# A change to a kernel

A Trainium2 kernel in raw Bass. Each change is traced through the code before it is run; then its result is given, and at the end why.

## The inputs

From the reference program:

~~~python
kernel_name = 'mk_adaln_d1_jaxref_r8_da27e5'
~~~

The reference program's inputs, by name, type and shape:

~~~text
L0_attn_x: float32 [32, 256, 128]
L0_attn_in_proj_w: float32 [256, 128]
L0_attn_in_proj_b: float32 [256]
L0_attn_conv_w: float32 [128, 1, 4]
L0_attn_conv_b: float32 [128]
L0_attn_A_log: float32 [128, 32]
L0_attn_B_w: float32 [32, 128]
L0_attn_B_b: float32 [32]
L0_attn_C_w: float32 [32, 128]
L0_attn_C_b: float32 [32]
L0_attn_dt_w: float32 [128, 128]
L0_attn_dt_b: float32 [128]
L0_attn_out_w: float32 [128, 128]
L0_attn_out_b: float32 [128]
L0_attn_ln_g: float32 [128]
L0_attn_ln_beta: float32 [128]
L0_ffn_Wg: float32 [128, 8]
L0_ffn_Wu: float32 [8, 128, 256]
L0_ffn_Wd: float32 [8, 256, 128]
L0_ffn_W1: float32 [128, 256]
L0_ffn_W2: float32 [256, 128]
L0_c: float32 [32, 128]
L0_wmod: float32 [128, 768]
~~~

## The kernel

This version passes the check below. Parts that the changes do not touch are left out, as marked.

~~~python
from contextlib import ExitStack
import numpy as np
import concourse.bass as bass
from concourse import mybir
F32 = mybir.dt.float32
BF16 = mybir.dt.bfloat16
U32 = mybir.dt.uint32
ALU = mybir.AluOpType
ACT = mybir.ActivationFunctionType
NB, L, D, N, K = 32, 256, 128, 32, 4
F, E, MOD = 256, 8, 6
P = 128
T = 16
TOK = T * NB
NT = TOK // P
SPT = P // NB
CH = L // T
BQ = P // N
BG = NB // BQ
HT = T // 2
COLS = P // NB
FT = F // P
EX = E + 1
ROWS = 32
HALVES = 2
HG = BG // HALVES
HBUF = 2
BATCHES, PER = 4, 4
TILES = (2 * TOK - E) // P + E
SIZES = [min(PER, TILES - m * PER) for m in range(BATCHES)]
SLOTS = TILES * P
SHARED = BATCHES
TAKES = 2
FAR = 1.0e9
CLIP, EPS = 10.0, 1e-5
DT_MIN, DT_MAX, DT_IN_MAX = 0.001, 0.2, 20.0
GATE_MIN = 0.25
UPS = [(2, SHARED), (8, 0), (9, 1), (12, 2), (13, 3)]
DECAYS_AT = [(0, 1, 0, 0, 4), (1, 1, 0, 4, 12), (2, 1, 0, 12, 14), (4, 1, 0, 14, 19), (5, 1, 0, 19, 23), (6, 1, 0, 23, N),
             (7, 0, 1, 0, 6), (8, 0, 1, 6, 10), (10, 0, 1, 10, 15), (11, 0, 1, 15, 22), (12, 0, 1, 22, 26), (14, 0, 1, 26, N)]
EXP_TABLE_AT = (4, 10, 14)
WORK = [
# ... lines 43 to 59 left out
STAGES = ("norm", "prep", "scan", "post", "ffn", "moe")
LAG = {"norm": -2, "prep": -1, "scan": 0, "post": 1, "ffn": 2, "moe": 3}
USES = {s: sum(u[2] == s for u in WORK) for s in STAGES}
ROUNDS = range(-2, CH)
TAIL = ("down3", "turn_y", "proj", "turn2", "logits")
DENSE = (CH - 2, CH - 1)
ORDER = [(q, e) for q in DENSE for e in range(EX)]
def active(stage, c):
    return 0 <= c - LAG[stage] < CH
def work_before(c):
    return sum(USES[s] * min(max(c - LAG[s], 0), CH) for s in STAGES)
def work_count(name, c):
    if c == CH:
        return work_before(CH) + 1 + TAIL.index(name)
    n = 0
    for _, _, stage, use in WORK:
        n += active(stage, c)
        if use == name:
            return work_before(c) + n
    raise KeyError(name)
def up_place(m, c):
    return len(UPS) * (c - LAG["ffn"]) + [batch for _, batch in UPS].index(m)
def up_of(n):
    return UPS[n % len(UPS)][1], n // len(UPS) + LAG["ffn"]
def down_round(m, c):
    return c + (m == 3)
def weights_loaded(m, q):
    return 16 * (sum(SIZES[m % 2::2]) * q + sum(SIZES[m % 2:m + 1:2]))
def macros(body):
    for c in ROUNDS:
        body(c)
def adaln_block(nc, x, in_w, in_b, conv_w, conv_b, a_log, b_w, b_b, c_w, c_b, dt_w, dt_b, out_w, out_b,
                ln_g, ln_beta, wg, w_ffn, c_t, wmod, out, slots_in, slots_out):
    ctx = ExitStack()
    with ctx:
        def sb(name, shape, dt=F32):
            return ctx.enter_context(nc.sbuf_tensor(name, shape, dt))
        def ps(name, shape):
            return ctx.enter_context(nc.psum_tensor(name, shape, F32))
        def sem(name):
            return ctx.enter_context(nc.semaphore(name))
# ... lines 101 to 124 left out
        scale_b = sb("scale_b", [P, 1, D])
        gate_b = sb("gate_b", [P, 1, D])
        b_b_row = sb("b_b_row", [P, N])
        row_mask = sb("row_mask", [P, ROWS])
# ... lines 129 to 190 left out
        shares = sb("shares", [P, 2, TAKES, NT])
        xg = sb("xg", [P, 2, PER, D])
        xg_t = sb("xg_t", [P, PER * P])
        yo = sb("yo", [P, 2, PER, D])
        yg = sb("yg", [P, TAKES, NT, D])
        base = sb("base", [P, 2, NT, D])
        hid = sb("hid", [P, HBUF, FT, TOK])
        w_dense = decay[:, 0:E * (F + FT * D) // (N * BQ), :, :].rearrange("p g n b -> p (g n b)")\
            .rearrange("p (e f) -> p e f", e=E)
        pick = counts[:, 0:TAKES * NT, :].rearrange("p (i j) e -> p i j e", i=TAKES)
        cw = starts[:, 0:NT, :]
        wmod_sb = hid[:, 0, :, :].rearrange("p f t -> p (f t)")[:, 0:MOD * D]
        gate_t = hid[:, 1, 0, :].rearrange("p (i d) -> p i d", i=4)
        scan_ps = ps("scan_ps", [P, BG // 2, 4 * D])
        y_ps = ps("y_ps", [P, NT, D])
        up_ps = [ps(f"up_ps{f}", [P, TOK]) for f in range(FT)]
# ... lines 207 to 278 left out
        dense_gelu = [sem(f"dense_gelu{f}") for f in range(FT)]
        dense_full = sem("dense_full")
        dense_read = sem("dense_read")
        pick_step = sem("pick_step")
        last_step = sem("last_step")
        base_step = sem("base_step")
        final_step = sem("final_step")
        stored = sem("stored")
        block = ctx.enter_context(nc.Block())
        params = [(in_w_sb[:, :], in_w), (in_b_sb[:, :], in_b), (conv_w_sb[:, :], conv_w), (conv_b_sb[:, :], conv_b),
# ... lines 289 to 291 left out
                  (cond[:, :], c_t), (wmod_sb[:, :], wmod)]
        x_steps = x.rearrange("b (c j t) d -> c t b j d", c=CH, t=SPT)
        out_steps = out.rearrange("b (c j t) d -> c t b j d", c=CH, t=SPT)
        LOADS = 16 * (SPT + 1)
        MOVES = 16 * SPT
        GATHERS = 16 * TAKES * NT
        def rows(t):
            return slice(t * NB, (t + 1) * NB)
        def dense_bank(n, f):
            return up_ps[f][:, :] if n % 2 == 0 else scan_ps[:, 2 + f, :]
        def at_step(k):
            return [u[1:] for u in WORK if u[0] == k]
        @block.sync
        def _(sp):
            def load_x(q):
                for t in range(SPT):
                    sp.dma_start(x_in[rows(t), 0:NT, :], x_steps[q, t]).then_inc(x_loaded, 16)
                ahead = min(q + 1, CH - 1) if isinstance(q, int) else q + 1
                sp.dma_start(x_in[rows(0), NT, :], x_steps[ahead, 0][:, 0, :]).then_inc(x_loaded, 16)
            for i, (dst, src) in enumerate(params):
                if i % 2 == 0:
# ... lines 313 to 317 left out
            for dst in slots_in:
                for m in range(0, TILES, 2 * PER):
                    n = min(2 * PER, TILES - m)
                    sp.dma_start(dst[m * P:(m + n) * P, :].rearrange("(u p) d -> p u d", p=P),
                                 xg[:, :, :, :].rearrange("p s u d -> p (s u) d")[:, 0:n, :]).then_inc(zeroed, 16)
            def find_experts(q, m):
                return [sp.value_load(expert[0:1, q % 2, s:s + 1], min_val=0, max_val=E - 1)
                        for s in range(m * PER, m * PER + SIZES[m])]
            def load_weights(m, q, experts):
                if m < 2 and q >= 1:
                    sp.wait_ge(work_full, work_count(f"down{m + 2}", q + 1 + m))
                if m >= 2:
                    sp.wait_ge(work_full, work_count(f"down{m - 2}", q + 2))
                for u in range(SIZES[m]):
                    sp.dma_start(w_batch[:, m % 2, u, :],
                                 w_ffn[bass.ds(experts[m * PER + u] + 1, 1)].rearrange("o p f -> (o p) f"))\
                      .then_inc(w_loaded[m % 2], 16)
            def load_slots(m, q):
                if m < 2 and q >= 1:
                    sp.wait_ge(work_full, work_count(f"turnx{m + 2}", q + 1))
                if m >= 2:
                    sp.wait_ge(work_full, work_count(f"turnx{m - 2}", q + 2))
                sp.dma_start(xg[:, m % 2, 0:SIZES[m], :],
                             slots_in[q % 2][m * PER * P:(m * PER + SIZES[m]) * P, :].rearrange("(u p) d -> p u d", p=P))\
                  .then_inc(xg_loaded[m % 2], 16)
            def store_slots(m, q):
                sp.wait_ge(work_read, work_count(f"down{m}", down_round(m, q + 2)))
                if m < 2 and q >= 2:
                    sp.wait_ge(gathered, GATHERS * (q - 1))
                sp.dma_start(slots_out[q % 2][m * PER * P:(m * PER + SIZES[m]) * P, :].rearrange("(u p) d -> p u d", p=P),
                             yo[:, m % 2, 0:SIZES[m], :]).then_inc(yo_stored[m % 2], 16)
            def store_out(q):
                for t in range(SPT):
                    sp.dma_start(out_steps[q, t], base[rows(t), q % 2, :, :]).then_inc(stored, 16)
            def body(c):
                norm, prep, scan, post, ffn, moe = (active(s, c) for s in STAGES)
                if moe:
                    store_slots(2, c - 3)
                    store_slots(3, c - 3)
                if ffn:
                    q = c - 2
                    sp.wait_ge(expert_done, q + 1)
                    experts = find_experts(q, 0)
                    load_weights(0, q, experts)
                    experts += find_experts(q, 1)
                    sp.wait_ge(scattered, GATHERS * (q + 1))
                    load_slots(0, q)
                    load_slots(1, q)
                    load_weights(1, q, experts)
                    experts += find_experts(q, 2) + find_experts(q, 3)
                    load_slots(2, q)
                    load_slots(3, q)
                    load_weights(2, q, experts)
                    load_weights(3, q, experts)
                if scan:
                    if c >= 1:
                        sp.wait_ge(x2_step, 3 * c)
                    for t in range(SPT):
                        sp.dma_start(x_res[rows(t), :, :], x_steps[c, t]).then_inc(x_res_loaded, 16)
                if ffn:
                    store_slots(0, c - 2)
                    store_slots(1, c - 2)
                if c == CH - 1:
                    sp.wait_ge(decay_turned, HALVES * (T * c + SPT))
                    for e in range(E):
                        sp.dma_start(w_dense[:, e, :], w_ffn[e + 1]).then_inc(dense_in, 16)
                if 0 < c + 3 < CH:
                    sp.wait_ge(xn_done, (NT + 1) * (c + 3))
                    load_x(c + 3)
                if moe:
                    q = c - 3
                    sp.wait_ge(final_step, 2 * (q + 1))
                    store_out(q)
            macros(body)
            q = CH - 3
            store_slots(2, q)
            store_slots(3, q)
            sp.wait_ge(final_step, 2 * (q + 1))
            store_out(q)
            sp.wait_ge(stored, MOVES * (q + 1))
            sp.wait_ge(final_step, 2 * (q + 2))
            store_out(q + 1)
            sp.wait_ge(last_step, 2)
            store_out(q + 2)
            sp.wait_ge(stored, MOVES * CH)
        CONSTS = 3 + 1 + 3
        CLIPPED = 3 + 1 + 5 + E + 2 + E * PER + TILES + 1
        SCALED = CLIPPED + 3
        @block.gpsimd
        def _(pool):
            nc.gpsimd.memset(ident[:, :], 0.0).then_inc(ident_set, 1)
            nc.gpsimd.memset(row_mask[:, :], 0.0).then_inc(ident_set, 1)
            pool.wait_ge(ident_set, 2)
            nc.gpsimd.affine_select(out=ident[:, :], in_=ident[:, :], compare_op=ALU.not_equal, fill=1.0, base=0,
                                    pattern=[[-1, P]], channel_multiplier=1).then_inc(diag_set, 1)
            for i in range(P // ROWS):
                pool.wait_ge(diag_set, i + 1)
                nc.gpsimd.affine_select(out=row_mask[:, :], in_=row_mask[:, :], compare_op=ALU.not_equal, fill=1.0,
                                        base=-i * ROWS, pattern=[[-1, ROWS]], channel_multiplier=1).then_inc(diag_set, 1)
            pool.wait_ge(diag_set, P // ROWS + 1)
            nc.gpsimd.memset(ones[:, :], 1.0).then_inc(ident_set, 1)
            pool.wait_ge(ident_set, 3)
            nc.gpsimd.affine_select(out=tri[:, :], in_=ones[:, :], compare_op=ALU.is_gt, fill=0.0, base=0,
                                    pattern=[[1, P]], channel_multiplier=-1).then_inc(diag_set, 1)
            pool.wait_ge(set_up, CONSTS)
            def settle():
                pool.wait_ge(started, 1)
            def inverse_root(var, ve, rstd, n, mv_done, ve_done, rstd_done, q, per):
                pool.wait_ge(mv_done, per * (q + 1))
                nc.gpsimd.tensor_tensor(ve[:, :], var, eps_t[:, 0:1].broadcast_to([P, n]), ALU.add).then_inc(ve_done, 1)
                pool.wait_ge(ve_done, q + 1)
                nc.gpsimd.tensor_tensor(rstd[:, :], ve[:, :], minus_half[:, 0:1].broadcast_to([P, n]),
                                        ALU.pow).then_inc(rstd_done, 1)
            def b_tile(half, i, q):
                if i == 0:
                    pool.wait_ge(b_kept, q + 1)
                    if q >= 1:
                        pool.wait_ge(added, HALVES * (T * (q - 1) + HT * (half + 1)))
                j = 2 * half + i
                last = nc.gpsimd.tensor_tensor(
                    b_rows[:, j, :, :, :],
                    b_tok[:, j, :].unsqueeze(1).unsqueeze(3).broadcast_to([P, ROWS // BQ, N, BQ]),
                    row_mask[:, :].rearrange("p (a b) -> p a b", b=BQ).unsqueeze(2).broadcast_to([P, ROWS // BQ, N, BQ]),
                    ALU.mult)
                if i == 1:
                    last.then_inc(rows_done[half], 1)
            def make_dtx(q):
                pool.wait_ge(dt_done, q + 1)
                if q >= 1:
                    pool.wait_ge(work_full, work_count("dtx1", q - 1))
                nc.gpsimd.tensor_tensor(dtx[:, :], dt[:, q % 2, :], xs[:, :], ALU.mult).then_inc(dtx_done, 1)
            def gather(q, i, tiles=range(NT)):
                for j in tiles:
                    nc.gpsimd.indirect_dma_start(
                        yg[:, i, j, :], None, slots_out[q % 2][:, :],
                        bass.IndirectOffsetOnAxis(ap=place[:, q % 2, i * NT + j:i * NT + j + 1], axis=0))\
                      .then_inc(gathered, 16)
            def body(c):
                norm, prep, scan, post, ffn, moe = (active(s, c) for s in STAGES)
                later = not isinstance(c, int)
                for k in range(T):
                    if k == 0 and scan:
                        b_tile(1, 0, c)
                        b_tile(1, 1, c)
                    if k == 1 and prep and c >= 0:
                        q = c + 1
                        pool.wait_ge(work_read, work_count("xc", c))
                        if later or q >= 1:
                            pool.wait_ge(xs_done, q)
                        n = (K + K) * q
                        for tap in range(K):
                            dst = cv if tap == 0 else scratch
                            if tap == 1 and q >= 1:
                                pool.wait_ge(dt_done, q)
# ... lines 472 to 524 left out
                    if k == 9 and ffn:
                        q = c - 2
                        pool.wait_ge(x2_step, 3 * (q + 1))
                        pool.wait_ge(base_step, 2 * q + 1)
                        nc.gpsimd.tensor_tensor(base[:, q % 2, :, :], base[:, q % 2, :, :], x2[:, :, :],
                                                ALU.add).then_inc(base_step, 1)
                    if k == 10:
# ... lines 532 to 575 left out
                    if k == 15 and moe:
                        q = c - 3
                        pool.wait_ge(weighed, q + 1)
                        pool.wait_ge(base_step, 2 * (q + 1))
                        nc.gpsimd.tensor_tensor(yg[:, 0, :, :], yg[:, 0, :, :], gate_b[:, :, :].broadcast_to([P, NT, D]),
                                                ALU.mult).then_inc(final_step, 1)
                        pool.wait_ge(final_step, 2 * q + 1)
                        nc.gpsimd.tensor_tensor(base[:, q % 2, :, :], base[:, q % 2, :, :], yg[:, 0, :, :],
                                                ALU.add).then_inc(final_step, 1)
            macros(body)
# ... lines 586 to 591 left out
            pool.wait_ge(base_step, 2 * (q - 1) + 1)
            nc.gpsimd.tensor_tensor(base[:, (q - 1) % 2, :, :], base[:, (q - 1) % 2, :, :], x2[:, :, :],
                                    ALU.add).then_inc(base_step, 1)
            inverse_root(mv2[:, :, 1], ve2, rstd2, NT, mv2_done, ve2_done, rstd2_done, q, NT)
# ... lines 596 to 615 left out
            pool.wait_ge(base_step, 2 * (q - 1))
            nc.gpsimd.tensor_tensor(yg[:, 0, :, :], yg[:, 0, :, :], gate_b[:, :, :].broadcast_to([P, NT, D]),
                                    ALU.mult).then_inc(final_step, 1)
            pool.wait_ge(final_step, 2 * (q - 2) + 1)
            nc.gpsimd.tensor_tensor(base[:, (q - 2) % 2, :, :], base[:, (q - 2) % 2, :, :], yg[:, 0, :, :],
                                    ALU.add).then_inc(final_step, 1)
            pool.wait_ge(dense_read, EX)
            nc.gpsimd.tensor_tensor(xg[:, 0, :, :], xg[:, 0, :, :], gate_b[:, :, :].broadcast_to([P, NT, D]),
                                    ALU.mult).then_inc(final_step, 1)
            pool.wait_ge(final_step, 2 * (q - 1) + 1)
            nc.gpsimd.tensor_tensor(base[:, (q - 1) % 2, :, :], base[:, (q - 1) % 2, :, :], xg[:, 0, :, :],
                                    ALU.add).then_inc(final_step, 1)
            pool.wait_ge(x2_step, 3 * (q + 1))
            pool.wait_ge(base_step, 2 * q + 1)
            nc.gpsimd.tensor_tensor(base[:, q % 2, :, :], base[:, q % 2, :, :], x2[:, :, :],
                                    ALU.add).then_inc(base_step, 1)
        @block.scalar
        def _(act):
# ... lines 634 to 641 left out
            def settle():
                act.wait_ge(started, 1)
            def exp_table():
                act.preload_act_table_set("natural_log_exp_and_others")
            def full(name, c):
                act.wait_ge(work_full, work_count(name, c))
            def decays(half, q, n0, n1):
                if n0 == 0:
                    act.wait_ge(dt_done, q + 1)
                    if not isinstance(q, int) or q >= 1:
                        act.wait_ge(decay_turned, HALVES * (T * (q - 1) + HT * (half + 1)))
                for n in range(n0, n1):
                    tokens = slice(half * HT * NB, (half + 1) * HT * NB)
                    groups = slice(half * HT * BG, (half + 1) * HT * BG)
                    nc.scalar.activation(decay[:, groups, n, :], dt[:, q % 2, tokens].rearrange("p (g b) -> p g b", b=BQ), ACT.Exp,
                                         scale=neg_a[:, n:n + 1]).then_inc(decay_made[half], 1)
            def gelu(m, c):
                n = up_place(m, c)
                width = TOK if m == SHARED else SIZES[m] * P
                for f in range(FT):
                    act.wait_ge(up_done[f], n + 1)
                    if f == 0 and n >= HBUF:
                        old, at = up_of(n - HBUF)
                        act.wait_ge(work_full, work_count(f"down{old}", down_round(old, at)))
                    nc.scalar.activation(hid[:, n % HBUF, f, 0:width], up_ps[f][:, 0:width], ACT.Gelu).then_inc(gelu_done[f], 1)
            def keep_slots(m, c):
                full(f"turnx{m}", c)
                n = up_place(m, c)
                if n >= 1:
                    act.wait_ge(up_done[FT - 1], n)
                nc.scalar.activation(xg_t[:, 0:SIZES[m] * P], work[:, 0:SIZES[m] * P], ACT.Copy).then_inc(work_read, 1)
            def keep_down(m, c):
                full(f"down{m}", c)
                n = 2 * (c - (3 if m == 3 else 2)) + m // 2
                if n >= 1:
                    act.wait_ge(yo_stored[m % 2], 16 * n)
                nc.scalar.activation(yo[:, m % 2, 0:SIZES[m], :].rearrange("p u d -> p (u d)"), work[:, 0:SIZES[m] * D],
                                     ACT.Copy).then_inc(work_read, 1)
            def dtx_half(half, q):
                if not isinstance(q, int) or q >= 1:
                    act.wait_ge(added, HALVES * (T * (q - 1) + HT * (half + 1)))
                nc.scalar.activation(dtx_tok[:, 2 * half:2 * half + 2, :],
                                     work[:, 0:2 * D].rearrange("p (j d) -> p j d", d=D), ACT.Copy).then_inc(work_read, 1)
            def body(c):
                norm, prep, scan, post, ffn, moe = (active(s, c) for s in STAGES)
                for k in range(T):
# ... lines 688 to 706 left out
                    if k == 3 and prep:
# ... lines 708 to 712 left out
                        for i in range(P // ROWS):
                            last = nc.scalar.activation(
                                xs[:, :].rearrange("p (j i s b) -> p i j s b", j=NT, i=P // ROWS, s=SPT)[:, i],
                                cv[:, :].rearrange("p (j s i b) -> p i j s b", j=NT, i=P // ROWS, s=SPT)[:, i],
                                ACT.Silu, bias=conv_b_sb[:, 0:1])
                        last.then_inc(xs_done, 1)
# ... lines 719 to 725 left out
                                             bias=in_b_sb[:, 1:2]).then_inc(work_read, 1)
                    if k == 5 and prep:
                        q = c + 1
                        act.wait_ge(work_read, work_count("dt", c))
                        nc.scalar.activation(dt_raw[:, :], dt_raw[:, :], ACT.Exp).then_inc(dt_exp_done, 1)
                        act.wait_ge(dt_exp_done, q + 1)
                        nc.scalar.activation(dt_raw[:, :], dt_raw[:, :], ACT.Ln, bias=1.0).then_inc(dt_log_done, 1)
                    if k == 5 and scan:
                        full("dtx1", c)
                        dtx_half(1, c)
                    if k == 7 and ffn:
                        q = c - 2
                        act.wait_ge(gap_done, q + 1)
                        nc.scalar.activation(rt[:, 1, :], rt[:, 0, :], ACT.Exp).then_inc(gap_exp, 1)
                    if k == 8 and ffn:
                        keep_slots(0, c)
                    if k == 9 and ffn:
                        gelu(0, c)
                        keep_slots(1, c)
                    if k == 10 and ffn:
                        gelu(1, c)
                    if k == 11 and ffn:
                        keep_down(0, c)
                        keep_slots(2, c)
                    if k == 12 and ffn:
                        keep_down(1, c)
                    if k == 13 and ffn:
                        keep_slots(3, c)
                        gelu(2, c)
                    if k == 13 and prep:
                        full("dtx0", c)
                        dtx_half(0, c + 1)
                    if k == 14 and ffn:
                        gelu(3, c)
                    if k == 14 and post:
                        full("turn2", c)
                        nc.scalar.activation(h2_t[:, :], work[:, :], ACT.Copy).then_inc(work_read, 1)
                    if k == 15 and norm:
                        full("turn", c)
                        nc.scalar.activation(h_t[:, 0:TOK], work[:, :], ACT.Copy).then_inc(work_read, 1)
                    if k in EXP_TABLE_AT and (c >= 0 or prep and k == EXP_TABLE_AT[0]):
                        exp_table()
                    for at, half, lag, n0, n1 in DECAYS_AT:
                        if at == k and (prep if lag else scan):
                            decays(half, c + lag, n0, n1)
            macros(body)
            def dense_gelus(n):
                if n == 0:
                    act.wait_ge(work_full, work_count("down2", CH - 1))
                elif n == 1:
                    act.wait_ge(work_full, work_count("down3", CH))
                else:
                    act.wait_ge(dense_full, n - 1)
                for f in range(FT):
                    act.wait_ge(dense_up[f], n + 1)
                    nc.scalar.activation(hid[:, n % HBUF, f, :], dense_bank(n, f), ACT.Gelu).then_inc(dense_gelu[f], 1)
            def gap(q):
                act.wait_ge(gap_done, q + 1)
                nc.scalar.activation(rt[:, 1, :], rt[:, 0, :], ACT.Exp).then_inc(gap_exp, 1)
            act.wait_ge(y_done, T * CH)
            act.wait_ge(work_full, work_count("turn_y", CH - 1))
            nc.scalar.activation(y_tok[:, :, :], y_ps[:, :, :], ACT.Copy).then_inc(y_kept, 1)
            keep_down(3, CH)
            gap(CH - 2)
            for n, (q, e) in enumerate(ORDER):
                if (q, e) == (CH - 1, 0):
                    full("turn2", CH)
                    act.wait_ge(dense_up[FT - 1], n)
                    nc.scalar.activation(h2_t[:, :], work[:, :], ACT.Copy).then_inc(work_read, 1)
                dense_gelus(n)
                if (q, e) == (CH - 1, 1):
                    exp_table()
                    gap(CH - 1)
        @block.vector
        def _(dve):
            nc.vector.memset(x_in[:, NT, :], 0.0).then_inc(set_up, 1)
            nc.vector.memset(c_diag[:, :, :], 0.0).then_inc(diag_clear, 1)
            nc.vector.memset(xg[:, :, :, :], 0.0).then_inc(cleared, 1)
            nc.vector.memset(edge[:, 0, :], 1.0).then_inc(set_up, 1)
            dve.wait_ge(diag_set, P // ROWS + 1)
            nc.vector.tensor_reduce(group_mask[:, :], row_mask[:, :].rearrange("p (a b) -> p b a", b=BQ),
                                    mybir.AxisListType.X, ALU.add).then_inc(set_up, 1)
            dve.wait_ge(set_up, 3)
            nc.vector.memset(edge[:, 0, CH - 1:CH], 0.0).then_inc(set_up, 1)
            nc.vector.memset(eps_t[:, :], EPS).then_inc(set_up, 1)
            nc.vector.memset(minus_half[:, :], -0.5).then_inc(set_up, 1)
            nc.vector.memset(zero_t[:, :], 0.0).then_inc(set_up, 1)
            nc.vector.memset(xc[:, 0:2 * NB], 0.0).then_inc(set_up, 1)
            nc.vector.memset(state[:, 1, :], 0.0).then_inc(set_up, 1)
            for e in range(E):
                nc.vector.memset(iota_e[:, 0, e:e + 1], float(e)).then_inc(set_up, 1)
            nc.vector.memset(hot[:, TAKES * NT, :], 0.0).then_inc(set_up, 1)
            nc.vector.memset(limits[:, :, :, :], FAR).then_inc(set_up, 1)
            n = 3 + 1 + 5 + E + 2
            dve.wait_ge(set_up, n)
            for e in range(1, E + 1):
                for i in range(PER):
                    nc.vector.memset(limits[:, e, 0:e, i:i + 1], float(i * P)).then_inc(set_up, 1)
            for i in range(TILES):
                nc.vector.memset(iota_s[:, i, :], float(i)).then_inc(set_up, 1)
            n += E * PER + TILES + 1
            def moments(src, bn, mv, tiles, mv_done):
                for j in range(tiles):
                    nc.vector.bn_stats(bn[:, j, :], src[:, j, :])
                nc.vector.drain()
                for j in range(tiles):
                    nc.vector.bn_aggr(mv[:, j, :], bn[:, j, :]).then_inc(mv_done, 1)
            def normalise(dst, src, mv, rstd, tiles, done):
                for j in range(tiles):
                    nc.vector.tensor_scalar(dst[:, j, :], src[:, j, :], mv[:, j, 0:1], rstd[:, j:j + 1],
                                            ALU.subtract, ALU.mult).then_inc(done, 1)
            dve.wait_ge(x_loaded, LOADS)
            moments(x_in, bn1, mv1, NT + 1, mv1_done)
            dve.wait_ge(params_in, 16 * len(params))
            nc.vector.tensor_scalar(neg_a[:, :], neg_a[:, :], -5.0, 2.0, ALU.max, ALU.min).then_inc(set_up, 1)
            dve.wait_ge(a_exp, 1)
            nc.vector.tensor_scalar(neg_a[:, :], neg_a[:, :], -1.0, None, ALU.mult).then_inc(set_up, 1)
            n += 1
            dve.wait_ge(rstd1_done, 1)
            normalise(h, x_in, mv1, rstd1, NT + 1, xn_done)
            dve.wait_ge(mod_ready, 1)
            sa, ca, ga, sb_ = (up_ps[0][:, i * D:(i + 1) * D] for i in range(4))
            cb, gb = (up_ps[1][:, i * D:(i + 1) * D] for i in range(2))
            nc.vector.tensor_copy(shift_a[:, 0, :], sa).then_inc(set_up, 1)
            nc.vector.tensor_scalar(scale_a[:, 0, :], ca, 1.0, None, ALU.add).then_inc(set_up, 1)
            nc.vector.tensor_copy(shift_b[:, 0, :], sb_).then_inc(set_up, 1)
            nc.vector.tensor_scalar(scale_b[:, 0, :], cb, 1.0, None, ALU.add).then_inc(set_up, 1)
            n += 4
            for g, dst in ((ga, gate_t[:, 3, :]), (gb, gate_b[:, 0, :])):
                dve.wait_ge(set_up, n)
                nc.vector.tensor_scalar(gate_t[:, 0, :], g, -1.0, None, ALU.mult).then_inc(set_up, 1)
                nc.vector.tensor_scalar(gate_t[:, 1, :], g, 0.0, 2.0, ALU.is_ge, ALU.mult).then_inc(set_up, 1)
                dve.wait_ge(set_up, n + 2)
                nc.vector.tensor_tensor(gate_t[:, 0, :], g, gate_t[:, 0, :], ALU.max).then_inc(set_up, 1)
                nc.vector.tensor_scalar(gate_t[:, 1, :], gate_t[:, 1, :], -1.0, None, ALU.add).then_inc(set_up, 1)
                dve.wait_ge(set_up, n + 4)
                nc.vector.scalar_tensor_tensor(out=dst, in0=gate_t[:, 0, :], scalar=GATE_MIN, in1=gate_t[:, 1, :],
                                               op0=ALU.max, op1=ALU.mult).then_inc(set_up, 1)
                n += 5
            dve.wait_ge(set_up, n)
            nc.vector.tensor_tensor(gate_g[:, 0, :], gate_t[:, 3, :], g_row[:, :], ALU.mult).then_inc(set_up, 1)
            dve.wait_ge(set_up, n + 1)
            nc.vector.tensor_tensor(gate_beta[:, 0, :], gate_t[:, 3, :], beta_row[:, :], ALU.mult).then_inc(started, 1)
            def settle():
                dve.wait_ge(started, 1)
            def full(name, c):
                dve.wait_ge(work_full, work_count(name, c))
            def first_convolution():
                dve.wait_ge(work_read, work_count("xc", -1))
                nc.vector.tensor_scalar(cv[:, :], xc[:, 0:TOK], conv_w_sb[:, 0:1], None, ALU.mult).then_inc(conv_step, 1)
                for tap in range(1, K):
                    dve.wait_ge(conv_step, 2 * tap - 1)
                    if tap == K - 1:
                        dve.wait_ge(work_read, work_count("xc_next", -1))
                    nc.vector.scalar_tensor_tensor(out=cv[:, :], in0=xc[:, tap * NB:tap * NB + TOK],
                                                   scalar=conv_w_sb[:, tap:tap + 1], in1=cv[:, :],
                                                   op0=ALU.mult, op1=ALU.add).then_inc(conv_step, 2)
                dve.wait_ge(conv_step, 2 * K - 1)
                nc.vector.tensor_scalar(xc[:, 0:2 * NB], xc[:, TOK:TOK + 2 * NB], 0.0, None, ALU.add).then_inc(conv_step, 1)
            def c_diagonal(half):
                nc.vector.scalar_tensor_tensor(
                    out=c_diag[:, half * HT * BG:(half + 1) * HT * BG, 0:BQ],
                    in0=work[:, 0:HT * NB].rearrange("p (g b) -> p g b", b=BQ), scalar=c_b_col[:, 0:1],
                    in1=group_mask[:, :].unsqueeze(1).broadcast_to([P, HT * BG, BQ]),
                    op0=ALU.add, op1=ALU.mult).then_inc(work_read, 1)
            def half_of(i):
                return scan_ps[:, i * HG // 2:(i + 1) * HG // 2, 0:2 * D]
            def rows_of_state(k, i):
                return state[:, k % 2, i * HG * D:(i + 1) * HG * D].rearrange("p (a d) -> p a d", d=2 * D)
            def decay_state(k, c):
                n = T * c + k
                for i in range(HALVES):
                    dve.wait_ge(decay_turned, HALVES * n + i + 1)
                    if not isinstance(c, int) or n >= 1:
                        dve.wait_ge(state_done, HALVES * (n - 1) + i + 1)
                    nc.vector.tensor_tensor(half_of(i), half_of(i), rows_of_state(k + 1, i), ALU.mult).then_inc(decayed, 1)
            def clip_state(k, c):
                n = T * c + k
                for i in range(HALVES):
                    dve.wait_ge(added, HALVES * n + i + 1)
                    if i == 0 and (not isinstance(c, int) or n >= 2):
                        dve.wait_ge(y_done, n - 1)
                    nc.vector.tensor_scalar(rows_of_state(k, i), half_of(i), -CLIP, CLIP, ALU.max,
                                            ALU.min).then_inc(state_done, 1)
            def body(c):
                norm, prep, scan, post, ffn, moe = (active(s, c) for s in STAGES)
                for k in range(T):
# ... lines 913 to 958 left out
                    if k == 8 and ffn:
                        q = c - 2
                        full(f"down{SHARED}", c)
                        if q >= 2:
                            dve.wait_ge(stored, MOVES * (q - 1))
                        nc.vector.tensor_tensor(base[:, q % 2, :, :], work[:, :].rearrange("p (j d) -> p j d", d=D),
                                                gate_b[:, :, :].broadcast_to([P, NT, D]), ALU.mult).then_inc(base_step, 1)
                        dve.wait_ge(base_step, 2 * q + 1)
                        nc.vector.sem_inc(work_read, 1)
# ... lines 968 to 1042 left out
            ROUTE = 4
            def keep_down(m, c):
                full(f"down{m}", c)
                n = 2 * (c - 2) + m // 2
                if n >= 1:
                    dve.wait_ge(yo_stored[m % 2], 16 * n)
                nc.vector.tensor_copy(yo[:, m % 2, :, :].rearrange("p u d -> p (u d)"), work[:, :]).then_inc(work_read, 1)
            def find_top(q):
                nc.vector.drain()
                for j in range(NT):
                    nc.vector.max(top_v[:, j, :], lg[:, j, :])
                nc.vector.drain()
                nc.vector.tensor_tensor(rt[:, 0, :], top_v[:, :, 1], top_v[:, :, 0], ALU.subtract).then_inc(gap_done, 1)
            def find_index(q):
                for j in range(NT):
                    nc.vector.max_index(top_i[:, j, :], top_v[:, j, :], lg[:, j, :]).then_inc(index_done, 1)
            def mark_taken(q):
                dve.wait_ge(index_done, NT * (q + 1))
                nc.vector.tensor_copy(top_f[:, :, :], top_i[:, :, 0:2]).then_inc(route_step, 1)
                dve.wait_ge(route_step, ROUTE * q + 1)
                if q >= 1:
                    dve.wait_ge(rank_made, q)
                for i in range(TAKES):
                    nc.vector.tensor_tensor(hot[:, i * NT:(i + 1) * NT, :], iota_e[:, :, :].broadcast_to([P, NT, E]),
                                            top_f[:, :, i:i + 1].broadcast_to([P, NT, E]), ALU.is_equal).then_inc(hot_done, 1)
            def share(q):
                dve.wait_ge(gap_exp, q + 1)
                n = ROUTE * q
                nc.vector.tensor_scalar(rt[:, 2, :], rt[:, 1, :], 1.0, None, ALU.add).then_inc(route_step, 1)
                dve.wait_ge(route_step, n + 2)
                nc.vector.reciprocal(shares[:, q % 2, 0, :], rt[:, 2, :]).then_inc(route_step, 1)
                dve.wait_ge(route_step, n + 3)
                nc.vector.tensor_tensor(shares[:, q % 2, 1, :], rt[:, 1, :], shares[:, q % 2, 0, :],
                                        ALU.mult).then_inc(route_step, 1)
            G = TAKES * NT
            RANK = 5
            def take_counts(q):
                dve.wait_ge(rank_made, q + 1)
                nc.vector.tensor_copy(counts[:, :, :], up_ps[1][:, 0:(G + 1) * E].rearrange("p (g e) -> p g e", e=E))\
                  .then_inc(rank_read, 1)
# ... lines 1083 to 1105 left out
            def find_experts(q):
                n = 2 * q
                nc.vector.tensor_tensor(beyond[:, :, :], ends[:, 1:E + 1].unsqueeze(1).broadcast_to([P, TILES, E]),
                                        iota_s[:, :, :].broadcast_to([P, TILES, E]), ALU.is_le).then_inc(expert_step, 1)
                dve.wait_ge(expert_step, n + 1)
                nc.vector.tensor_reduce(expert_f[:, :], beyond[:, :, :], mybir.AxisListType.X, ALU.add).then_inc(expert_step, 1)
                dve.wait_ge(expert_step, n + 2)
                if q >= 2:
                    dve.wait_ge(w_loaded[1], weights_loaded(BATCHES - 1, q - 2))
                nc.vector.tensor_scalar(expert[:, q % 2, :], expert_f[:, :], float(E - 1), None, ALU.min).then_inc(expert_done, 1)
            def weigh_first(q):
                dve.wait_ge(gathered, GATHERS * (q + 1))
                nc.vector.tensor_tensor(yg[:, 0, :, :], yg[:, 0, :, :],
                                        shares[:, q % 2, 0, :].unsqueeze(2).broadcast_to([P, NT, D]), ALU.mult)\
                  .then_inc(half_weighed, 1)
            def weigh_second(q):
                dve.wait_ge(half_weighed, q + 1)
                for j in range(NT):
                    last = nc.vector.scalar_tensor_tensor(
                        out=yg[:, 0, j, :], in0=yg[:, 1, j, :], scalar=shares[:, q % 2, 1, j:j + 1], in1=yg[:, 0, j, :],
                        op0=ALU.mult, op1=ALU.add)
                last.then_inc(weighed, 1)
            macros(body)
            def top(q):
                full("logits", q + 1)
                nc.vector.tensor_copy(lg[:, :, :], work[:, 0:NT * E].rearrange("p (j e) -> p j e", e=E)).then_inc(work_read, 1)
                find_top(q)
                find_index(q)
            def weights_of(q):
                dve.wait_ge(index_done, NT * (q + 1))
                nc.vector.tensor_copy(top_f[:, :, :], top_i[:, :, 0:2]).then_inc(route_step, 1)
                share(q)
                n = (TAKES + TAKES + 1) * (q - DENSE[0])
                for i in range(TAKES):
                    nc.vector.tensor_tensor(pick[:, i, :, :], iota_e[:, :, :].broadcast_to([P, NT, E]),
                                            top_f[:, :, i:i + 1].broadcast_to([P, NT, E]), ALU.is_equal).then_inc(pick_step, 1)
                dve.wait_ge(pick_step, n + TAKES)
                dve.wait_ge(route_step, ROUTE * (q + 1))
                for i in range(TAKES):
                    nc.vector.tensor_tensor(pick[:, i, :, :], pick[:, i, :, :],
                                            shares[:, q % 2, i, :].unsqueeze(2).broadcast_to([P, NT, E]),
                                            ALU.mult).then_inc(pick_step, 1)
                dve.wait_ge(pick_step, n + 2 * TAKES)
                nc.vector.tensor_tensor(cw[:, :, :], pick[:, 0, :, :], pick[:, 1, :, :], ALU.add).then_inc(pick_step, 1)
            def read_dense(n):
                q, e = ORDER[n]
                bank = scan_ps[:, n % 2, :].rearrange("p (j d) -> p j d", d=D)
                acc = xg[:, q % 2, :, :]
                dve.wait_ge(dense_full, n + 1)
                if e == 0:
                    dve.wait_ge(stored, MOVES * (q - 1))
                    nc.vector.tensor_tensor(base[:, q % 2, :, :], bank, gate_b[:, :, :].broadcast_to([P, NT, D]),
                                            ALU.mult).then_inc(base_step, 1)
                    dve.wait_ge(base_step, 2 * q + 1)
                    nc.vector.sem_inc(dense_read, 1)
                elif e == 1:
                    dve.wait_ge(pick_step, (TAKES + TAKES + 1) * (q - DENSE[0] + 1))
                    nc.vector.tensor_tensor(acc, bank, cw[:, :, 0:1].broadcast_to([P, NT, D]), ALU.mult)\
                      .then_inc(dense_read, 1)
                else:
                    dve.wait_ge(dense_read, n)
                    for j in range(NT):
                        last = nc.vector.scalar_tensor_tensor(out=acc[:, j, :], in0=bank[:, j, :],
                                                              scalar=cw[:, j, e - 1:e], in1=acc[:, j, :],
                                                              op0=ALU.mult, op1=ALU.add)
                    last.then_inc(dense_read, 1)
            q = CH - 1
            top(q - 1)
            full("turn_y", CH)
            for j in range(NT):
                tokens = slice(j * P, (j + 1) * P)
                last = nc.vector.tensor_tensor(
                    yz[:, tokens].rearrange("p (s g b) -> p s g b", g=COLS, b=BQ),
                    work[:, tokens].rearrange("p (g s b) -> p s g b", g=COLS, b=BQ),
                    z_act[:, q % 2, tokens].rearrange("p (s g b) -> p s g b", g=COLS, b=BQ), ALU.mult)
            last.then_inc(work_read, 1)
            weights_of(q - 1)
            read_dense(0)
            full("proj", CH)
            dve.wait_ge(h_res_done, q + 1)
            dve.wait_ge(x2_step, 3 * q)
            nc.vector.tensor_tensor(o[:, :, :].rearrange("p j d -> p (j d)"), work[:, :],
                                    h_res[:, q % 2, :], ALU.add).then_inc(work_read, 1)
            dve.wait_ge(work_read, work_count("proj", CH))
            moments(o, bn2, mv2, NT, mv2_done)
            dve.wait_ge(rstd2_done, q + 1)
            normalise(o, o, mv2, rstd2, NT, on_done)
            read_dense(1)
            read_dense(2)
            dve.wait_ge(x2_step, 3 * (q + 1))
            moments(x2, bn3, mv3, NT, mv3_done)
            read_dense(3)
            dve.wait_ge(rstd3_done, q + 1)
            dve.wait_ge(work_full, work_count("turn2", CH - 1))
            dve.wait_ge(scattered, GATHERS * (q - 1))
            normalise(h2, x2, mv3, rstd3, NT, n2_done)
            for e in (4, 5, 6):
                read_dense(e)
            weigh_first(q - 2)
            read_dense(7)
            weigh_second(q - 2)
            read_dense(8)
            top(q)
            weights_of(q)
            for e in range(EX):
                read_dense(EX + e)
            dve.wait_ge(dense_read, 2 * EX)
            nc.vector.tensor_tensor(xg[:, q % 2, :, :], xg[:, q % 2, :, :], gate_b[:, :, :].broadcast_to([P, NT, D]),
                                    ALU.mult).then_inc(last_step, 1)
            dve.wait_ge(last_step, 1)
            dve.wait_ge(base_step, 2 * (q + 1))
            nc.vector.tensor_tensor(base[:, q % 2, :, :], base[:, q % 2, :, :], xg[:, q % 2, :, :],
                                    ALU.add).then_inc(last_step, 1)
        @block.tensor
        def _(pe):
            pe.wait_ge(cond_ready, 1)
            nc.tensor.matmul(up_ps[0][:, :], cond[:, :], wmod_sb[:, 0:4 * D], start=True, stop=True)
            nc.tensor.matmul(up_ps[1][:, 0:2 * D], cond[:, :], wmod_sb[:, 4 * D:], start=True, stop=True).then_inc(mod_ready, 1)
            pe.wait_ge(started, 1)
            pe.wait_ge(diag_set, 1)
            def free_work(name, c):
                count = work_count(name, c) - 1
                if not isinstance(c, int) or count >= 1:
                    pe.wait_ge(work_read, count)
            def place_of(k, g):
                return k // SPT * P + g // 2 * ROWS + k % SPT * BG + g % 2 * BQ
            def turn_decays(k, q):
                n = T * q + k
                if k % HT == 0:
                    pe.wait_ge(decay_made[k // HT], N * (q + 1))
                for i in range(HALVES):
                    if not isinstance(q, int) or n >= 1:
                        pe.wait_ge(state_done, HALVES * (n - 1) + i + 1)
                    for g in range(i * HG, (i + 1) * HG):
                        at = place_of(k, g)
                        last = nc.tensor.matmul(scan_ps[:, g // 2, g % 2 * D:(g % 2 + 1) * D],
                                                decay[:, at // BQ, :, :].rearrange("p n b -> p (n b)"), ident[:, :],
                                                start=(g % 2 == 0), stop=True, is_transpose=True, skip_group_check=True)
                    last.then_inc(decay_turned, 1)
            def add_inputs(k, q):
                n = T * q + k
                if k == 0:
                    pe.wait_ge(work_read, work_count("dtx0", q - 1))
                    pe.wait_ge(rows_done[0], q + 1)
                if k == HT:
                    pe.wait_ge(work_read, work_count("dtx1", q))
                    pe.wait_ge(rows_done[1], q + 1)
                j = k // SPT
                for i in range(HALVES):
                    pe.wait_ge(decayed, HALVES * n + i + 1)
                    for g in [*range(i * HG, (i + 1) * HG, 2), *range(i * HG + 1, (i + 1) * HG, 2)]:
                        strip = slice(g // 2 * ROWS, (g // 2 + 1) * ROWS)
                        at = k % SPT * BG + g % 2 * BQ
                        last = nc.tensor.matmul(scan_ps[:, g // 2, g % 2 * D:(g % 2 + 1) * D],
                                                b_rows[strip, j, at // BQ, :, :].rearrange("p n b -> p (n b)"),
                                                dtx_tok[strip, j, :], start=False, stop=True, skip_group_check=True)
                    last.then_inc(added, 1)
            def read_out(k, q):
                n = T * q + k
                pe.wait_ge(state_done, HALVES * (n + 1))
                if k == 0:
                    pe.wait_ge(work_read, work_count("c0", q - 1))
                    if not isinstance(q, int) or q >= 1:
                        pe.wait_ge(y_kept, q)
                if k == HT:
                    pe.wait_ge(work_read, work_count("c1", q))
                blocks = c_diag[:, :, :].rearrange("p g b -> p (g b)")
                for g in range(BG):
                    tile, place = g % COLS, k % SPT * (BG // COLS) + g // COLS
                    at = place_of(k, g) // BQ * NB - place * BQ
                    last = nc.tensor.matmul(y_ps[rows(tile), k // SPT, :], blocks[:, at:at + NB],
                                            state[:, k % 2, g * D:(g + 1) * D], start=(place == 0),
                                            stop=(place == NB // BQ - 1))
                last.then_inc(y_done, 1)
            def turn(src, tiles):
                for i, j in enumerate(tiles):
                    last = nc.tensor.transpose(work[:, i * P:(i + 1) * P], src(j), ident[:, :])
                return last
            def use(name, c):
                free_work(name, c)
                if name in ("dtx0", "dtx1"):
                    q = c + 1 if name == "dtx0" else c
                    pe.wait_ge(dtx_done, q + 1)
# ... lines 1289 to 1316 left out
                elif name[:5] == "turnx":
                    m = int(name[5])
                    q = c - 2
                    pe.wait_ge(xg_loaded[m % 2], 16 * (2 * q + m // 2 + 1))
                    last = turn(lambda j: xg[:, m % 2, j, :], range(SIZES[m]))
                elif name == "proj":
                    for j in range(NT):
# ... lines 1324 to 1343 left out
            def uses(k, place, c):
                for where, stage, name in at_step(k):
                    if where == place and active(stage, c):
                        use(name, c)
# ... lines 1348 to 1403 left out
            def dense_products(n):
                q, e = ORDER[n]
                if n == 0:
                    for f in range(FT):
# ... lines 1408 to 1419 left out
            def dense_down(n):
                q, e = ORDER[n]
                w = w_shared if e == 0 else w_dense[:, e - 1, :]
                if n < 2:
                    pe.wait_ge(state_done, HALVES * T * CH)
                else:
                    pe.wait_ge(dense_read, n - 1)
                for f in range(FT):
                    pe.wait_ge(dense_gelu[f], n + 1)
                for j in range(NT):
                    for f in range(FT):
                        last = nc.tensor.matmul(scan_ps[:, n % 2, j * D:(j + 1) * D], hid[:, n % HBUF, f, j * P:(j + 1) * P],
                                                w[:, F + f * D:F + (f + 1) * D], start=(f == 0), stop=(f == FT - 1))
                last.then_inc(dense_full, 1)
            read_out(T - 1, CH - 1)
            use("down3", CH)
# ... lines 1436 to 1439 left out
            use("proj", CH)
            for n in range(2, EX):
                dense_products(n)
                dense_down(n - 1)
            use("turn2", CH)
            dense_down(EX - 1)
            dense_products(EX)
            dense_products(EX + 1)
            use("logits", CH)
            dense_down(EX)
            for n in range(EX + 2, 2 * EX):
                dense_products(n)
                dense_down(n - 1)
            dense_down(2 * EX - 1)
_INS = ["x", "in_w", "in_b", "conv_w", "conv_b", "a_log", "b_w", "b_b", "c_w", "c_b", "dt_w", "dt_b", "out_w",
        "out_b", "ln_g", "ln_beta", "wg", "w_ffn", "c_t", "wmod"]
def kernel(**inputs):
# ... lines 1457 to 1459 left out
    def rows_of(v):
        return np.broadcast_to(v, (P, v.shape[0]))
    laid = {
# ... lines 1463 to 1479 left out
        "w_ffn": np.concatenate([
            np.concatenate([g["ffn_W1"][None], g["ffn_Wu"]]),
            np.concatenate([g["ffn_W2"][None], g["ffn_Wd"]]).reshape(EX, FT, P, D).transpose(0, 2, 1, 3).reshape(EX, P, FT * D),
        ], axis=2),
        "c_t": np.tile(g["c"].T, (1, SPT)),
# ... lines 1485 to 1488 left out
    for name in _INS:
        a = np.ascontiguousarray(laid[name])
        arrays[f"in_{name}"] = a
        args.append(nc.dram_tensor(f"in_{name}", a.shape, mybir.dt.from_np(a.dtype), kind="ExternalInput").ap())
    args.append(nc.dram_tensor("out_y", (NB, L, D), F32, kind="ExternalOutput").ap())
    for name in ("slots_in", "slots_out"):
        args.append([nc.dram_tensor(f"{name}{i}", (SLOTS, D), F32, kind="Internal").ap() for i in range(2)])
# ... lines 1496 to 1499 left out
~~~

## The check

Each version is built for the chip and then run in the instruction-level simulator with its race detector on. The run must end, and the outputs must be finite and agree with the reference within bounds. A version can fail by a data race, a semaphore race, a deadlock, NaN or inf, wrong values, a read of memory that it has not written, or a refusal by the build. The simulator fills memory that was never written with NaN and refuses most reads of bytes that still belong to an earlier tile. The race detector takes semaphore waits and drains, with what follows from them, as order. Queue order serves between TensorE's matmuls and transposes, except in the row-tile case below; on another engine it does not order a compute instruction's write after an earlier compute instruction's read, whatever the distance. It also counts as data races, when nothing orders them, two engines on one PSUM bank and 32-partition quadrant, reads included; two matmuls from different row tiles of one tiling mode into one bank and quadrant; and two Pool instructions in which different Q7 cores both read or both write the same 16 partitions, the cores being counted from each operand's start partition. A wait on an engine's compute instruction covers its earlier compute instructions. Most reads of SBUF or PSUM bytes last written under another tensor's name are refused, padding included.

## Change 1, to the kernel above

~~~diff
--- before.py
+++ after.py
@@ -397,8 +397,9 @@
             sp.wait_ge(stored, MOVES * (q + 1))
             sp.wait_ge(final_step, 2 * (q + 2))
             store_out(q + 1)
-            sp.wait_ge(last_step, 2)
-            store_out(q + 2)
+            sp.wait_ge(last_step, 6)
+            for t in range(0, SPT, 2):
+                sp.dma_start(out_steps[q + 2, t], base[rows(t), (q + 2) % 2, :, :]).then_inc(stored, 16)
             sp.wait_ge(stored, MOVES * CH)
         CONSTS = 3 + 1 + 3
         CLIPPED = 3 + 1 + 5 + E + 2 + E * PER + TILES + 1
@@ -796,6 +797,9 @@
                 if (q, e) == (CH - 1, 1):
                     exp_table()
                     gap(CH - 1)
+            act.wait_ge(last_step, 6)
+            for t in range(1, SPT, 2):
+                act.dma_start(out_steps[CH - 1, t], base[rows(t), (CH - 1) % 2, :, :]).then_inc(stored, 16)
         @block.vector
         def _(dve):
             nc.vector.memset(x_in[:, NT, :], 0.0).then_inc(set_up, 1)
@@ -1207,15 +1211,25 @@
             read_dense(8)
             top(q)
             weights_of(q)
-            for e in range(EX):
+            for e in range(EX - 2):
                 read_dense(EX + e)
-            dve.wait_ge(dense_read, 2 * EX)
-            nc.vector.tensor_tensor(xg[:, q % 2, :, :], xg[:, q % 2, :, :], gate_b[:, :, :].broadcast_to([P, NT, D]),
-                                    ALU.mult).then_inc(last_step, 1)
-            dve.wait_ge(last_step, 1)
+            acc, total = xg[:, q % 2, :, :], base[:, q % 2, :, :]
+            dve.wait_ge(dense_read, 2 * EX - 2)
+            nc.vector.tensor_tensor(acc, acc, gate_b[:, :, :].broadcast_to([P, NT, D]), ALU.mult).then_inc(last_step, 1)
             dve.wait_ge(base_step, 2 * (q + 1))
-            nc.vector.tensor_tensor(base[:, q % 2, :, :], base[:, q % 2, :, :], xg[:, q % 2, :, :],
-                                    ALU.add).then_inc(last_step, 1)
+            for n in (2 * EX - 2, 2 * EX - 1):
+                e = ORDER[n][1]
+                bank = scan_ps[:, n % 2, :].rearrange("p (j d) -> p j d", d=D)
+                dve.wait_ge(last_step, 1 + 2 * (n - 2 * EX + 2))
+                nc.vector.tensor_tensor(total, total, acc, ALU.add).then_inc(last_step, 1)
+                dve.wait_ge(dense_full, n + 1)
+                dve.wait_ge(last_step, 2 + 2 * (n - 2 * EX + 2))
+                for j in range(NT):
+                    last = nc.vector.scalar_tensor_tensor(out=acc[:, j, :], in0=bank[:, j, :], scalar=cw[:, j, e - 1:e],
+                                                          in1=gate_b[:, 0, :], op0=ALU.mult, op1=ALU.mult)
+                last.then_inc(last_step, 1)
+            dve.wait_ge(last_step, 5)
+            nc.vector.tensor_tensor(total, total, acc, ALU.add).then_inc(last_step, 1)
         @block.tensor
         def _(pe):
             pe.wait_ge(cond_ready, 1)
~~~

### Trace

1. The diff, hunk by hunk.
 - Sync tail: `last_step` target 2 becomes 6. `store_out(q + 2)` becomes DMAs for t = 0, 2 only, from `base` slot 1 to `out_steps[15, t]`, incrementing `stored`.
 - Scalar tail: new wait `last_step` 6, then DMAs for t = 1, 3, on `stored`.
 - Vector tail: `read_dense` runs 7 times instead of 9. The wait on `dense_read` drops from 18 to 16. The gate multiply is moved ahead, and experts 7 and 8 become a gated product into `acc` (`xg` slot 1) plus an add into `total` (`base` slot 1). `last_step` has 6 increments. PSUM banks read are `scan_ps[:, 0]` and `scan_ps[:, 1]`.

2. Constants. T = 16, NB = 32, so TOK = 512, NT = 4, SPT = 4, CH = 16, EX = 9 and MOVES = 64. BQ = 4, BG = 8, so `scan_ps` is [128, 4, 512]: four planes of 512 fp32, one bank each. In the sync tail q = 13; in the vector tail q = 15.

3. Sync and scalar store: is each piece stored once, from the right slot? On sync `out_steps[q + 2, t]` is step 15 and `(q + 2) % 2` is 1, for t = 0 and 2, rows 0:32 and 64:96. Scalar uses `CH - 1` = 15, slot 1, t = 1 and 3, rows 32:64 and 96:128. The four pieces are the four that `store_out(15)` would have written, with the same shape [32, 4, 128], and their destinations are disjoint. `rows`, `out_steps` and `base` are all in the enclosing scope. A plain fp32 copy from the ACT queue is legal HWDGE work by the Trainium skill's DMA page.

4. Does `stored` still count right? Each of 16 chunks gives 4 × 16 = 64, in all 1024. Chunk 15 gives 2 × 16 from sync and 2 × 16 from scalar, still 64. The last wait is `stored` ≥ MOVES * CH = 1024, which needs every increment, so it covers the scalar DMAs too.

5. Can the scalar increments meet an earlier wait on `stored` in place of others? The waits near the end are DVE at 832 (`read_dense(0)`, q = 14), DVE at 896 (`read_dense(9)`, q = 15) and sync at 896. Scalar issues only after `last_step` 6, which DVE reaches after its own wait for 896 in program order. So the scalar increments come after 896 has already been counted. Before that, store 14 is held back by sync's own `sp.wait_ge(stored, MOVES * (q + 1))` = 896, so 896 can be met only by chunks 0 to 13. Sync's wait at 896 might execute late, while scalar increments arrive, but the 896 counts that satisfy it are the same ones. No wait lies between 896 and 1024, so chunk 14's increments mixing with chunk 15's on two queues is harmless.

6. Vector `dense_read` count. Each `read_dense` gives 1, `e == 0` through `sem_inc`. n = 0..8 gives 9, and n = 9..15 raises it to 16. The new wait is 2 * EX - 2 = 16: met by n = 15, whose `last.then_inc` covers its four instructions.

7. Who else needs 17 or 18? `dense_down(n)` waits `dense_read` ≥ n - 1: n = 16 needs 15, n = 17 needs 16. Both arrive. Pool waits for EX = 9. `dense_gelus(17)` waits `dense_full` ≥ 16, not `dense_read`. The waits of `dense_products` are partly left out. Its last call, n = 17, precedes `dense_down(16)`, which makes `dense_full` 17, which the old `read_dense(16)` needed to raise `dense_read` to 17. A hidden wait for 17 there would already have stuck. No deadlock follows.

8. Run of the new vector lines. `acc * gate_b` → `last_step` 1.
 - n = 16: wait 1 + 0 = 1; `total += acc` → 2. Wait `dense_full` 17 and `last_step` 2. Four products, the last → 3.
 - n = 17: wait 1 + 2 = 3; add → 4. Wait `dense_full` 18 and `last_step` 4. Products → 5.
 - Wait 5; add → 6. Both stores wait for 6, so they see the final add.
 No wait exceeds what comes before it.

9. Same-engine hazards. Is `acc` overwritten while the add still reads it? The products for n = 16 wait for 2, those for n = 17 for 4, each being that add's increment. Is `acc` read before all four slices are written? The waits 3 and 5 sit on the last of four instructions, which covers the earlier ones. `total` read-modify-writes follow one another through waits 3 and 5, each above the previous add's 2 and 4. The initial in-place multiply follows the wait for 16.

10. `total` against Pool and DMA. Pool adds `x2` into `base` slot 1 and makes `base_step` 2 * 16 = 32. DVE waits `base_step, 2 * (q + 1)` = 32 before the first add. Pool's wait is `base_step` ≥ 31, given by `read_dense(9)`, so nothing there waits on the moved code. Pool's other tail work uses `xg[:, 0]` and `base` slot 0 (q - 1 = 14); DVE uses slot 1. Chunk 13's store from slot 1 is finished by the 896 wait in `read_dense(9)`.

11. PSUM banks. n = 16 reads plane 0 after `dense_full` 17. Meanwhile `dense_down(17)` may write plane 1, last read by n = 15, and it waits for `dense_read` 16. n = 17 reads plane 1 after `dense_full` 18; PE issues nothing afterwards. Is plane 0 overwritten after the n = 16 read, now that this read no longer raises `dense_read`? There is no `dense_down(18)`, so no write follows. Likewise `dense_down(16)` into plane 0 waits for 15, the read of n = 14. The dense up banks are `up_ps` or planes 2 and 3, neither touched by the new reads.

12. Values. ORDER[16] is (15, 7) and ORDER[17] is (15, 8). The loop `range(7)` handles e = 0..6. The new sum is base + gate·Σ(1..6) + bank7·cw[6]·gate + bank8·cw[7]·gate. `scalar_tensor_tensor` gives (in0 op0 scalar) op1 in1, as the existing accumulation and the gate setup use it. This equals the former result apart from fp32 rounding. `cw` was ready by `pick_step`, waited in `read_dense(10)`.

13. Operand legality. `bank[:, j, :]`, `acc[:, j, :]` and `gate_b[:, 0, :]` are all [128, 128]; the scalar is [128, 1]. Only one tensor input is in PSUM, as the Trainium skill's PSUM page demands, and all start at partition 0. `gate_b` is only read at this stage. The rebound Python names `n`, `e`, `acc` and `last` have no later reader in this function that expects old values.

14. Scalar queue end. Its wait on `last_step` comes after `dense_gelus(17)` in program order, so the gelu that feeds `dense_down(17)` is already issued. There is no cycle.

15. Weighing. No fault was found. The riskiest new access is the product writing `acc` while the previous add may still read it, closed by `dve.wait_ge(last_step, 2 + 2 * (n - 2 * EX + 2))`. Next is the shared `stored`, closed by the final total of 1024 and the two 896 waits. Residual doubt is a stricter semaphore rule for two queues and the unprinted parts. The forecast is that the version passes.

Verdict before the run: it passes the check (chance of passing: 91 in 100).

### Result

The version passed the check.

## Why change 1 passed

A near version deadlocked:

~~~text
DeadlockException: Deadlock detected!
simulate(): machine quiescent with 11 timeline(s) still parked — deadlock:
  Core 0: DVE is stuck at I-13548 (TensorScalarPtr, kernel.py:1075): gap_exp (Sem153) is 15 and must be >= 16. Everything found on this core that adds to it has run; ACT I-8242 (Activation, kernel.py:785) is the last in program order.
  Core 0: SP is stuck at I-4016 (DMACopy, kernel.py:402): last_step (Sem184) is 0 and must be >= 6. DVE I-13600 (TensorTensor, kernel.py:1218) would add 1, but comes 39 instructions after I-13548, where DVE is stuck; 5 more instructions would add to it.
[cut]
~~~

From that version to this one:

~~~diff
--- before.py
+++ after.py
@@ -795,10 +795,10 @@
                     nc.scalar.activation(h2_t[:, :], work[:, :], ACT.Copy).then_inc(work_read, 1)
                 dense_gelus(n)
+                if (q, e) == (CH - 1, 1):
+                    exp_table()
+                    gap(CH - 1)
             act.wait_ge(last_step, 6)
             for t in range(1, SPT, 2):
                 act.dma_start(out_steps[CH - 1, t], base[rows(t), (CH - 1) % 2, :, :]).then_inc(stored, 16)
-                if (q, e) == (CH - 1, 1):
-                    exp_table()
-                    gap(CH - 1)
         @block.vector
         def _(dve):
~~~

The added scalar tail stands after the whole loop over `ORDER`. `if (q, e) == (CH - 1, 1):` with `gap(CH - 1)` is still inside that loop, so the exp that `share` needs is issued before `act.wait_ge(last_step, 6)`. The exp at `k == 7` in `body` raises `gap_exp` 14 times (q = 0 to 13), then `gap` raises it once for `CH - 2` and once for `CH - 1`: 16.

In the near version the `if` stood inside the store loop, after the loop over `ORDER` had ended with (q, e) = (15, 8). It was therefore never true, and no sixteenth increment was emitted. The message agrees: `gap_exp` is 15, DVE needs 16, and everything found that adds to it has run. DVE stops in `share` at `dve.wait_ge(gap_exp, q + 1)`, q = 15, before any `last_step` increment, so SP waits at 0 of 6.

Even with a true condition the place would likely deadlock, since scalar would first wait for `last_step` 6 (not run). The deciding rule comes from the code: the increment that DVE's chain to `last_step` needs must be emitted, and on the scalar queue it must come before the wait on `last_step`. The message confirms the missing increment.

For the shortened `dense_read` count, `dense_down(17)` asks for 16, which `read_dense(15)` gives.

On a chip. No chip run of this version is shown, and a pass in the simulator leaves that open.

The trace in hindsight. The forecast was right. One sentence of step 10 is false: Pool's other tail work is not confined to `xg[:, 0]` and `base` slot 0, because it also scales `yg[:, 0]` and adds it into `base[:, (q - 2) % 2, :, :]`, which is slot 1 for chunk 13. That add is harmless, since sync stores chunk 13 only after `final_step` 28, and DVE waits for `stored` 896 in `read_dense(9)` before it writes slot 1 for chunk 15. Steps 6 to 9 carry the pass on the vector side: `dense_read` reaches 16, and `last_step` runs 1 to 6 with each wait met by an earlier increment. Steps 4 and 5 close `stored`: 16 × 64 = 1024, with 896 held by chunks 0 to 13. Step 14 is the place the near version broke, yet it names only the gelu behind `dense_gelus(17)` and leaves out `gap(CH - 1)` and `gap_exp` 16, on which DVE's way to `last_step` also rests. Step 7 touches the left-out `dense_products` but argues from the printed order of calls. The pass settles, for the simulator, the doubt in step 15 about two queues incrementing `stored`.

To carry over. When a wait and stores are added at the end of an engine's stream, list every increment that engine owes to the chain producing the awaited semaphore, and check that each is emitted before the wait and under a condition that is still true where it stands.
